# A change to a kernel

A Trainium2 kernel in raw Bass. Each change is traced through the code before it is run; then its result is given, and at the end why.

## The inputs

From the reference program:

~~~python
kernel_name = 'mk_sandwich_d2_jaxref_r8_255d4e'
~~~

The reference program's inputs, by name, type and shape:

~~~text
L0_attn_hidden_states: float32 [2, 1024, 256]
L0_attn_slope_rate: float32 [16, 1, 1]
L0_attn_w_qkv: float32 [6144, 256]
L0_attn_w_gate: float32 [2048, 256]
L0_attn_w_out: float32 [256, 2048]
L0_attn_norm_w: float32 [2048]
L0_ffn_gate_w: float32 [16, 256]
L0_ffn_w_gate_up: float32 [16, 256, 352]
L0_ffn_w_down: float32 [16, 176, 256]
L0_ffn_shared_gate_up: float32 [256, 704]
L0_ffn_shared_down: float32 [352, 256]
L1_attn_Wq: float32 [256, 256]
L1_attn_bq: float32 [256]
L1_attn_Wk: float32 [256, 32]
L1_attn_bk: float32 [32]
L1_attn_Wv: float32 [256, 32]
L1_attn_bv: float32 [32]
L1_attn_Wo: float32 [256, 256]
L1_attn_bo: float32 [256]
L1_ffn_w_gate_up: float32 [2048, 256]
L1_ffn_w_down: float32 [256, 1024]
~~~

## The kernel

This version passes the check below. Parts that the changes do not touch are left out, as marked.

~~~python
import math
import numpy as np
import concourse.bass as bass
from concourse import mybir
from concourse.alu_op_type import AluOpType as ALU
from contextlib import ExitStack
F32 = mybir.dt.float32
F32R = mybir.dt.float32r
BF16, F16 = mybir.dt.bfloat16, mybir.dt.float16
I32 = mybir.dt.int32
ACT = mybir.ActivationFunctionType
AX = mybir.AxisListType
P = 128
BATCH, SEQ, HID = 2, 1024, 256
TOK = BATCH * SEQ
TT = TOK // P
KT = HID // P
SEG = 512
# ... lines 19 to 24 left out
DMA = 16
# ... lines 26 to 34 left out
class Scope:
# ... lines 36 to 53 left out
    def sb(self, name, shape, dt=F32):
        if name in self.row_names:
            first, self.row_used = self.row_used, self.row_used + math.prod(shape[1:])
            part = self.row[:, first:self.row_used]
            if len(shape) == 4:
                part = part.rearrange("p (a b c) -> p a b c", a=shape[1], b=shape[2])
            return part
# ... lines 61 to 118 left out
class Norms:
# ... lines 120 to 233 left out
    def dve_first(self, dve, chain, arrived):
        at = slice(TPS, 2 * TPS)
        for j in range(TPS):
            dve.wait_ge(arrived[j], DMA)
# ... lines 238 to 304 left out
class AttentionOutput:
# ... lines 306 to 332 left out
        at = self.columns(g)
# ... lines 334 to 337 left out
        at = self.columns(g)
# ... lines 339 to 342 left out
        at = self.columns(g)
# ... lines 344 to 347 left out
        at = self.columns(g)
        act.wait_ge(self.spread_ready, g + 1)
        act.activation(self.root[:, at], self.spread[:, at], ACT.Sqrt).then_inc(self.root_ready, 1)
    def pe_turn(self, pe, g, banks):
        pe.wait_ge(self.spread_ready, g + 1)
        for half in range(2):
            for i in range(2):
                for f in range(KT):
                    at = slice((2 * half + i) * P, (2 * half + i + 1) * P)
                    last = pe.transpose(banks[half][:, i * HID + f * P:i * HID + (f + 1) * P], self.keep.acc[:, g, f, at], self.keep.ident[:])
            last.then_inc(self.back, 1)
    def act_take(self, act, g, banks):
        act.wait_ge(self.factor_ready, g + 1)
        for half in range(2):
            act.wait_ge(self.back, 2 * g + half + 1)
            for i in range(2):
                t = g * TPS + 2 * half + i
                last = act.activation(self.y[:, t, :], banks[half][:, i * HID:(i + 1) * HID], ACT.Copy, scale=self.factor[:, t:t + 1])
            last.then_inc(self.y_ready, 1)
def linear_attention(nc, keep, x, slope, w_pairs, wout_pairs, norm_w, output, after):
    with Scope(nc, "lin") as c:
# ... lines 369 to 373 left out
        two = lambda n, dt=F32: c.sb(n, [P, 2, SEG], dt)
# ... lines 375 to 384 left out
        q_mm, k_mm, v_mm, g_mm, t_mm, s_mm, d_mm, o_mm, w_mm = (sem(n + "_mm") for n in "qkvgtsdow")
# ... lines 386 to 400 left out
        def pe_pass(pe, hp, first, last_pass=False):
# ... lines 402 to 424 left out
            for seg in range(SEGS):
# ... lines 426 to 453 left out
                for b in range(2):
# ... lines 455 to 464 left out
                    last.then_inc(v_mm, 1)
# ... lines 466 to 526 left out
        HALVES = (slice(0, 512), slice(512, 1024))
# ... lines 528 to 543 left out
        def act_split(act, hp):
            act.wait_ge(raw_in, DMA * (hp + 1))
            for half in HALVES:
                act.activation(w_hi[:, :, half], raw[:, :, half], ACT.Copy).then_inc(w_hi_done, 1)
# ... lines 548 to 550 left out
        def act_pass(act, hp, first, last):
            for seg in range(SEGS):
# ... lines 553 to 561 left out
                for b in range(2):
                    act.wait_ge(v_mm, 2 * t + 1 + b)
# ... lines 564 to 623 left out
        def dve_split_half(dve, hp, n):
            dve.wait_ge(w_hi_done, 2 * hp + 1 + n)
            half = HALVES[n]
            dve.tensor_tensor(w_lo[:, :, half], raw[:, :, half], w_hi[:, :, half].bitcast(F32), ALU.subtract).then_inc(w_lo_done, 1)
# ... lines 628 to 630 left out
        def accumulate(dve, t, seg):
            for f in range(KT):
                dve.wait_ge(w_mm, 2 * t + 1 + f)
                part = keep.acc[:, seg, f, :]
                dve.tensor_tensor(part, part, bank[4 + f][:], ALU.add).then_inc(acc_sb, 1)
        def dve_pass(dve, hp, first, last, chain, norms_chain=None):
            for seg in range(SEGS):
# ... lines 638 to 658 left out
                if closing:
# ... lines 660 to 663 left out
                    after.dve_late_stats(dve, norms_chain, "y", seg - 1, lambda half: dve.wait_ge(output.y_ready, 2 * seg - 1 + half))
# ... lines 665 to 703 left out
        def pool_pass(pool, hp, first, last=False):
            for seg in range(SEGS):
# ... lines 706 to 712 left out
                part = keep.squares[:, seg * SEG:(seg + 1) * SEG]
                for a in range(2):
# ... lines 715 to 718 left out
                    pool.tensor_tensor(part, part, sq[:, a, :], ALU.add).then_inc(squares_sb, 1)
# ... lines 720 to 814 left out
class Affine:
# ... lines 816 to 821 left out
    def statistics(self, dve, chain, tiles, g, half):
        js = (2 * half, 2 * half + 1)
# ... lines 824 to 848 left out
class AddNorm:
# ... lines 850 to 854 left out
    def statistics(self, dve, chain, g, half):
        self.affine.statistics(dve, chain, self.y[:, g * TPS:(g + 1) * TPS, :], g, half)
# ... lines 857 to 870 left out
        a, at = self.affine, slice(2 * h, 2 * h + 2)
# ... lines 872 to 921 left out
class TurnNorm:
# ... lines 923 to 926 left out
    def statistics(self, dve, chain, g, half):
        self.affine.statistics(dve, chain, self.keep.x[:, g * TPS:(g + 1) * TPS, :], g, half)
# ... lines 929 to 964 left out
class Signals:
    NAMES = ("up_hi", "up_lo", "g_mm", "u_mm")
    def __init__(self, nc, c):
        self.made = {n: c.sem(f"ffn_{n}") for n in self.NAMES}
        with ExitStack() as sooner:
            self.q3 = sooner.enter_context(nc.sbuf_tensor("window_q3", [P, RR, WPAIRS, 4, WIN], F32))
            self.q2 = sooner.enter_context(nc.sbuf_tensor("window_q2", [P, REP, WPAIRS * WIN], F32))
# ... lines 972 to 1165 left out
        after = AddNorm(c, keep, "after", y, None, keep.last_added)
# ... lines 1167 to 1317 left out
        self.before, self.every = c.sb("before", [P, P], BF16), c.sb("every", [P, P], BF16)
# ... lines 1319 to 1342 left out
        made, upto, before = self.made, self.upto, self.before
# ... lines 1344 to 1435 left out
        left, one, weight = ((self.score, self.ones[:, 0], self.keep.weight1), (self.rest, self.ones[:, 1], self.keep.weight2))[n]
# ... lines 1437 to 1471 left out
        both = rest.rearrange("p (b t) e -> p b t e", b=1).broadcast_to([P, 2, TT, NE])
# ... lines 1473 to 1664 left out
def experts(nc, keep, expert_down, tokens_x, sorted_y):
    y, output, norms, w_up, w_down, gate_w, expert_up = keep.route
    with Scope(nc, "route") as c:
# ... lines 1668 to 1679 left out
        with nc.Block() as block:
# ... lines 1681 to 1710 left out
            def _(dve):
                chain = Chain(dve, own)
                norms.dve_late_stats(dve, chain, "x", L - 1)
                norms.dve_late_stats(dve, chain, "y", L, lambda half: dve.wait_ge(output.y_ready, 2 * L + half + 1))
# ... lines 1715 to 1810 left out
def moe_keep(keep, c):
# ... lines 1812 to 1817 left out
    keep.arrived = [c.sem(f"arrived{t}") for t in range(TT)]
    keep.xs_in = [c.sem(f"xs_in{b}") for b in range(4)]
    keep.k_moved = [c.sem(f"k_moved{b}") for b in range(BATCH)]
# ... lines 1821 to 1827 left out
WH, WD, WG, WIN = 16, 16, 2, 32
REP = WH // WG
STEP = WIN // 2
USED = SEQ // WIN * STEP + STEP
WPAIRS = SEQ // WIN // 2
GD = WG * WD
RR = REP // 4
class WindowWeights:
    def __init__(self, c):
# ... lines 1837 to 1840 left out
        self.bq, self.bkv = sb("bq", [P, RR]), sb("bkv", [2 * GD, 1])
        self.zero, self.arrived, self.split_hi, self.split_lo = (c.sem(n) for n in ("wkv_zero", "win_arrived", "win_split_hi", "win_split_lo"))
    def sp_load(self, sp, w):
        loads = [(self.wq[:], w["Wq"].rearrange("(k p) n -> p k n", p=P))]
        loads += [(self.wkv[:, :, n * GD:(n + 1) * GD], w[name].rearrange("(k p) n -> p k n", p=P)) for n, name in enumerate(("Wk", "Wv"))]
        loads += [(self.bkv[n * GD:(n + 1) * GD, :], w[name]) for n, name in enumerate(("bk", "bv"))]
# ... lines 1847 to 1850 left out
        for to, source in loads:
            sp.dma_start(to, source).then_inc(self.arrived, DMA)
    def pool_zero(self, pool):
        pool.memset(self.wkv[:], 0.0).then_inc(self.zero, 1)
    def act_high(self, act):
        act.wait_ge(self.arrived, self.loads * DMA)
# ... lines 1857 to 1864 left out
PER_BATCH = TT // BATCH
class GroupNorm:
# ... lines 1867 to 1881 left out
    def part(self, k, i):
# ... lines 1883 to 1899 left out
    def dve_apply(self, dve, k, tiles, done):
        dve.wait_ge(self.affine_ready[k], 1)
        for i in tiles:
            dve.tensor_scalar(self.part(k, i), self.source(k)[:, self.tiles[i], :], self.mean_var[k][:, i, 0:1], self.scale[k][:, i:i + 1],
                              ALU.subtract, ALU.mult).then_inc(done, 1)
    def act_apply(self, act, k, tiles):
        act.wait_ge(self.affine_ready[k], 2)
        for i in tiles:
            act.activation(self.part(k, i), self.source(k)[:, self.tiles[i], :], ACT.Identity,
# ... lines 1909 to 1941 left out
    def dve_x_by_tile(self, dve, chain):
        for i in range(self.n + 1):
            if i < self.n:
                dve.wait_ge(self.z_ready["y"], i + 1)
                xs = self.keep.x[:, self.tiles[i], :]
                dve.tensor_tensor(xs, xs, self.part("y", i), ALU.add).then_inc(self.added, 1)
# ... lines 1948 to 1959 left out
    def pe_turn(self, pe, banks):
        for j in range(TPS):
            self.pe_wait_x(pe, j)
            for k in range(KT):
                last = pe.transpose(banks[k][:, j * P:(j + 1) * P], self.part("x", j)[:, k * P:(k + 1) * P], self.keep.ident[:])
                if j == TPS - 1:
                    last.then_inc(self.turned, 1)
    def pe_turn_tail(self, pe, bank):
        self.pe_wait_x(pe, TPS)
        for k in range(KT):
            last = pe.transpose(bank[:, k * TAIL_ROWS:(k + 1) * TAIL_ROWS], self.part("x", TPS)[0:TAIL_ROWS, k * P:(k + 1) * P],
# ... lines 1971 to 1973 left out
        at, _ = self.columns()
# ... lines 1975 to 1983 left out
        at, _ = self.columns()
# ... lines 1985 to 1988 left out
        at = self.columns()[1]
# ... lines 1990 to 1992 left out
    keep.sorted_y = sorted_y
def window_attention(nc, keep, y, weights, before, turn, fetched, signals, w):
    with Scope(nc, "tail") as c:
        sb = c.sb
        sorted_y = keep.sorted_y
        q3, q2 = signals.q3, signals.q2
        sb("rest_of_split", [P, 256])
        bank = signals.bank
        net = Swiglu(nc, c, keep, y, bank, SHARED, SHARED_EARLY, keep.shared)
        net.split_before = True
        ffn = Swiglu(nc, Room(c, signals, False), keep, y, bank, FFN, 0, SwigluWeights(Room(c, signals, False), FFN, fetched, signals.first, True), True)
        oP = sb("oP", [P, BATCH, RR, WPAIRS * 2 * WIN])
        spare = sb("spare", [P, TPS, HID])[:]
        own, pool_own, taken = c.sem("own"), c.sem("pool_own"), c.sem("taken")
        turned = bank[6:8]
        turn.banks = turned
        RING, AHEAD = 8, 3
        got = keep.acc[:].rearrange("p s k t -> p (s k t)").rearrange("p (b r f) -> p b r f", b=2, r=RING)
        z = {"y": [spare, before.z[:, 0:1, :]], "x": [turn.z, before.z[:, 1:2, :]]}
        power, powered, table = sb("power", [P, USED_TILES]), c.sem("powered"), sb("table", [P, 1])
        zero, zero_made = sb("zero", [P, 1]), c.sem("zero_made")
        used = [GroupNorm(c, f"used{b}", keep, y, list(range(b * PER_BATCH, b * PER_BATCH + USED_TILES)), z, True, power, True, (2, 3) if b == 0 else ()) for b in range(BATCH)]
        rest = [GroupNorm(c, f"rest{b}", keep, y, list(range(b * PER_BATCH + USED_TILES, (b + 1) * PER_BATCH)), z, False, power) for b in range(BATCH)]
        ORDER = [t for group in used + rest for t in group.tiles]
        STEPS = [(g, j) for g in range(SHARED_EARLY, SEGS) for j in range(net.J)]
        arrived = keep.arrived
        wq_hi, wq_lo, wkv_hi, wkv_lo = weights.wq_hi, weights.wq_lo, weights.wkv_hi, weights.wkv_lo
        wo, bo, bq, bkv = weights.wo, weights.bo, weights.bq, weights.bkv
        qT = sb("qT", [P, BATCH, RR, USED])
        kvT = keep.squares[0:2 * GD, 0:BATCH * USED].rearrange("p (b t) -> p b t", b=BATCH)
        k2 = keep.more.rearrange("p (h g n) -> p h g n", h=2, g=WG)
        VS = 2 * GD + 2 * WG
        v2 = sb("v2", [P, BATCH, WPAIRS, VS])
        vdup = oP[:, 1].rearrange("p r n -> p (r n)").rearrange("p (m h g k) -> p m h g k", m=WPAIRS, h=2, g=WG)
        less, prob = ([a[:, x, :] for x in range(2)] for a in (net.silu, net.h))
        pT, raw_o = [sb(f"pT{x}", [P, SEG])[:] for x in range(2)], [sb(f"raw_o{x}", [P, 4, VS])[:] for x in range(2)]
        most, inv = ([sb(f"{n}{x}", [P, SEG // WIN]) for x in range(2)] for n in ("most", "inv"))
        o = [sb(f"o{x}", [P, 4 * 2 * GD])[:] for x in range(2)]
        k_zero, v_zero, v_one = keep.k_zero, keep.v_zero, keep.v_one
        vdup_sb, oP_sb = (c.sem(n) for n in ("vdup", "oP"))
        q3_sb = [c.sem(f"q3_{n}") for n in range(BATCH * RR)]
        q_mm, kv_mm, v_mm, q_sb, kv_sb, v_sb = (c.sem(n) for n in ("q_mm", "kv_mm", "v_mm", "q_sb", "kv_sb", "v_sb"))
        s_mm, most_sb, less_sb, prob_sb, t_mm, pT_sb, o_mm, raw_o_sb, inv_sb, o_sb, y_mm, y_sb = (
            c.sem(n) for n in ("s_mm", "most", "less", "prob", "t_mm", "pT", "o_mm", "raw_o", "inv", "o", "y_mm", "y_done"))
        k_moved, q_moved = keep.k_moved, [c.sem(f"q_moved{n}") for n in range(BATCH * RR)]
        HALF = USED // 2
        JOBS = [(b, rr, mq) for b in range(BATCH) for mq in range(4) for rr in range(RR)]
        NJ, NB = len(JOBS), len(JOBS) // BATCH
        kv_bank, q_bank, v_bank, tail_bank = (bank[0:2], turned), (bank[2:4], turned), (bank[5], bank[7]), (bank[2], bank[5])
        rows = lambda b, half, n=1: slice(b * 2 * GD + half * GD, b * 2 * GD + (half + n) * GD)
        by_window = lambda a: a.rearrange("p (w k) -> p w k", k=WIN)
        spread_w = lambda a: a.rearrange("p (w o) -> p w o", o=1).broadcast_to([P, SEG // WIN, WIN])
        pair = lambda n: JOBS[n][0] * TT // 4 + JOBS[n][2]
        PARTS = (slice(0, 4), slice(4, WPAIRS))
        def arranged(n, part):
            b, rr = n // RR, n % RR
            return (q3[rows(b, 0, 2), rr, PARTS[part]].rearrange("p m r q -> p r m q"),
                    q2[rows(b, 0, 2), rr * 4:rr * 4 + 4, :].rearrange("p r (m q) -> p r m q", q=WIN)[:, :, PARTS[part], :])
        def move_q(eng, b, rr, rs):
            eng.wait_ge(q_sb, 2 * (b * RR + rr) + 2)
            for r in rs:
                for half in range(2):
                    eng.dma_start(q2[rows(b, half), rr * 4 + r, :],
                                  qT[r * GD:(r + 1) * GD, b, rr, half * STEP:half * STEP + WPAIRS * WIN]).then_inc(q_moved[b * RR + rr], DMA)
        def value_blocks(b):
            for half in range(2):
                for g in range(WG):
                    at = (half * WG + g) * WIN
                    col = half * GD + g * WD
                    yield (v2[at:at + WIN, b, :, col:col + WD],
                           v_bank[b][at:at + WIN, :].rearrange("p (m n) -> p m n", n=GD)[:, :, g * WD:(g + 1) * WD])
        with nc.Block() as block:
            @block.sync
            def _(sp):
                weights.sp_load(sp, w)
                sp.wait_ge(k_zero, 1)
                for b in range(BATCH):
                    sp.wait_ge(kv_sb, 2 * b + 2)
                    for half in range(2):
                        for g in range(WG):
# ... lines 2073 to 2085 stand in the diff
                chain = Chain(pool, pool_own)
                weights.pool_zero(pool)
                for norm in (before, turn):
                    pool.memset(norm.affine.power[:], -0.5).then_inc(norm.affine.powered, 1)
                pool.memset(zero[:], 0.0).then_inc(zero_made, 1)
                pool.memset(power[:], -0.5).then_inc(powered, 1)
                pool.wait_ge(powered, 1)
# ... lines 2093 to 2098 stand in the diff
                        pool.wait_ge(taken, n - RING + 1)
                    if n >= AHEAD:
                        pool.wait_ge(arrived[ORDER[n - AHEAD]], 2 * DMA)
                    for x, slot in enumerate((keep.slot1, keep.slot2)):
                        pool.indirect_dma_start(out=got[:, x, n % RING, :], out_offset=None, in_=sorted_y,
                                                in_offset=bass.IndirectOffsetOnAxis(ap=slot[:, t:t + 1], axis=0)).then_inc(arrived[t], DMA)
                    if n == 5:
                        a.pool_scale(pool, chain, "y")
                    if n == 6:
                        a.pool_scale(pool, chain, "x")
                c0.pool_scale(pool, chain, "y")
                for n in range(NJ):
                    pool.wait_ge(raw_o_sb, n + 1)
                    pool.wait_ge(inv_sb, n + 1)
                    if n >= 2:
                        pool.wait_ge(oP_sb, n - 1)
                    pool.tensor_tensor(o[n % 2].rearrange("p (j i d) -> p j i d", j=4, d=WD), raw_o[n % 2][:, :, 0:2 * GD].rearrange("p j (i d) -> p j i d", d=WD),
                                       inv[n % 2][:].rearrange("p (j i o) -> p j i o", j=4, o=1).broadcast_to([P, 4, 2 * WG, WD]), ALU.mult).then_inc(o_sb, 1)
                    if n == 3:
                        c1.pool_scale(pool, chain, "y")
                    if n == 4:
                        c0.add(pool)
                    if n == 5:
                        a.pool_shift_x(pool)
                    if n == 6:
                        before.affine.scale_and_shift(pool, chain, 0)
                    if n == 7:
                        b.pool_shift_x(pool)
                    if n == 8:
                        c1.add(pool)
                    if n == 10:
                        turn.affine.scale_and_shift(pool, chain, 0)
            @block.vector
            def _(dve):
                chain = Chain(dve, own)
                (a, b), (c0, c1) = used, rest
                def weigh(group, *places):
                    for i in places:
                        t = group.tiles[i]
                        n = ORDER.index(t)
                        if t // TPS >= SHARED_EARLY:
                            dve.wait_ge(net.y_sb, 2 * (t // TPS - SHARED_EARLY + 1))
                        dve.wait_ge(arrived[t], 2 * DMA)
                        chain.link(dve.scalar_tensor_tensor(y[:, t, :], got[:, 0, n % RING, :], keep.weight1[:, t:t + 1], y[:, t, :], ALU.mult, ALU.add))
                        dve.scalar_tensor_tensor(y[:, t, :], got[:, 1, n % RING, :], keep.weight2[:, t:t + 1], y[:, t, :], ALU.mult, ALU.add).then_inc(taken, 1)
                        dve.wait_ge(taken, n + 1)
                        group.dve_stats(dve, chain, "y", i)
                def arrange(n, part):
                    dve.wait_ge(q_moved[n], 8 * DMA)
                    to, source = arranged(n, part)
                    dve.tensor_copy(to, source).then_inc(q3_sb[n], 1)
                weigh(a, 0)
                net.dve_product(dve, *STEPS[0])
                weigh(a, 1, 2)
                net.dve_product(dve, *STEPS[1])
                net.dve_product(dve, *STEPS[2])
                weigh(a, 3, 4)
                a.dve_known(dve, chain, "y")
                net.dve_product(dve, *STEPS[3])
                a.dve_x_scaled(dve, chain)
                net.dve_product(dve, *STEPS[4])
                a.dve_apply(dve, "x", a.by_dve, a.z_dve)
                net.dve_product(dve, *STEPS[5])
                weights.dve_low(dve)
                a.dve_low(dve, turned)
                a.dve_low_tail(dve, tail_bank[0])
                dve.wait_ge(v_zero, 1)
                for i in range(2 * WG):
                    dve.memset(v2[i * WIN:(i + 1) * WIN, :, :, 2 * GD + i:2 * GD + i + 1], 1.0).then_inc(v_one, 1)
                weigh(b, 0, 1)
                weigh(b, 2, 3, 4)
                b.dve_known(dve, chain, "y")
                b.dve_x_scaled(dve, chain)
                for i in range(NJ + 7):
                    if i < NJ:
                        x = i % 2
                        scores = by_window(bank[x][:])
                        dve.wait_ge(s_mm, i + 1)
                        dve.tensor_reduce(most[x][:], scores, AX.X, ALU.max).then_inc(most_sb, 1)
                        dve.wait_ge(most_sb, i + 1)
                        if i >= 2:
                            dve.wait_ge(prob_sb, i - 1)
                        dve.tensor_tensor(by_window(less[x]), scores, spread_w(most[x][:]), ALU.subtract).then_inc(less_sb, 1)
                    if i == NJ - 3:
                        dve.wait_ge(a.shifted, a.n)
                        before.add(dve, 0)
                    if i == NJ - 2:
# ... lines 2186 to 2193 stand in the diff
                    if 2 <= i < 5:
                        weigh(c0, i - 2)
                    if i == 4:
                        c0.dve_known(dve, chain, "y")
                    if 5 <= i < 8:
                        weigh(c1, i - 5)
                    if i == 7:
                        c1.dve_known(dve, chain, "y")
                    if 4 <= i < NJ + 4:
                        n = i - 4
                        dve.wait_ge(raw_o_sb, n + 1)
                        if n >= 2:
                            dve.wait_ge(o_sb, n - 1)
                        dve.reciprocal(inv[n % 2][:].rearrange("p (j i) -> p j i", j=4), raw_o[n % 2][:, :, 2 * GD:VS]).then_inc(inv_sb, 1)
                    if 5 <= i < NJ + 5:
                        n = i - 5
                        bb, rr, mq = JOBS[n]
                        dve.wait_ge(o_sb, n + 1)
                        if bb and mq == 0 and rr == 0:
                            dve.wait_ge(v_mm, BATCH)
                        dve.transpose(oP[:, bb, rr, mq * 4 * 2 * WIN:(mq + 1) * 4 * 2 * WIN], o[n % 2]).then_inc(oP_sb, 1)
                    if i == NB - 1:
                        arrange(RR, 0)
                        arrange(RR, 1)
                    if 7 <= i and JOBS[i - 7][1] == RR - 1:
                        t = pair(i - 7)
                        if t % 4 >= 2:
                            dve.wait_ge(rest[t // 4].z_ready["y"], rest[t // 4].n)
                        dve.wait_ge(y_mm, t + 1)
                        dve.tensor_tensor(y[:, 2 * t:2 * t + 2, :], bank[5][:].rearrange("p (a f) -> p a f", a=2),
                                          bo[:].rearrange("p (o f) -> p o f", o=1).broadcast_to([P, 2, HID]), ALU.add).then_inc(y_sb, 1)
                        if t < 2:
                            dve.wait_ge(y_sb, t + 1)
                            before.statistics(dve, chain, 0, t)
                    if i == NJ - 1:
                        dve.wait_ge(s_mm, NJ)
                        ffn.dve_low_up(dve, 0)
                    if i == NJ + 1:
                        ffn.dve_low_up(dve, 1)
                    if i == NJ + 3:
                        turn.dve_low(dve, 0)
                    if i == NJ + 4:
                        for half in range(2):
                            before.statistics(dve, chain, 1, half)
                    if i == NJ + 6:
                        ffn.dve_low_up(dve, 2)
            @block.scalar
            def _(act):
                (a, b), (c0, c1) = used, rest
                def take_kv(b):
                    for n in range(2):
                        act.wait_ge(kv_mm, 2 * b + n + 1)
                        act.activation(kvT[:, b, n * HALF:(n + 1) * HALF], kv_bank[b][n][0:2 * GD, 0:HALF], ACT.Identity, bias=bkv[:, 0:1]).then_inc(kv_sb, 1)
                def take_q(b, rr):
                    for n in range(2):
                        i = (b * RR + rr) * 2 + n
                        act.wait_ge(q_mm, i + 1)
# ... lines 2251 to 2258 stand in the diff
                            last = act.activation(vdup[GD:2 * GD, :, half, g, :], v, ACT.Copy)
                    last.then_inc(vdup_sb, 1)
                def values(b):
                    act.wait_ge(v_one, 2 * WG)
                    act.wait_ge(v_mm, b + 1)
                    for to, source in value_blocks(b):
                        last = act.activation(to, source, ACT.Copy)
                    last.then_inc(v_sb, 1)
                def arrange(n, part):
                    act.wait_ge(q_moved[n], 8 * DMA)
                    to, source = arranged(n, part)
                    act.activation(to, source, ACT.Copy).then_inc(q3_sb[n], 1)
                net.act_step(act, *STEPS[0])
                net.act_step(act, *STEPS[1])
                weights.act_high(act)
                net.act_step(act, *STEPS[2])
                act.wait_ge(zero_made, 1)
                act.activation(k2, zero[:, 0:1].rearrange("p (h g n) -> p h g n", h=1, g=1).broadcast_to([P, 2, WG, WPAIRS * WIN]), ACT.Copy).then_inc(k_zero, 1)
                net.act_step(act, *STEPS[3])
                flat_v = v2[:].rearrange("p b m n -> p (b m n)")
                act.activation(flat_v, zero[:, 0:1].broadcast_to([P, BATCH * WPAIRS * VS]), ACT.Copy).then_inc(v_zero, 1)
                net.act_step(act, *STEPS[4])
                net.act_output(act, SHARED_EARLY)
                net.act_step(act, *STEPS[5])
                a.act_apply(act, "x", (0, 1, 4))
                a.act_high(act, turned)
                a.act_high_tail(act, tail_bank[0])
                net.act_output(act, SEGS - 1)
                take_kv(0)
# ... lines 2288 to 2299 stand in the diff
                        b.act_apply(act, "x", range(b.n))
                    if i == 2:
                        b.act_high(act, turned)
                        b.act_high_tail(act, tail_bank[1])
                    if i == 4:
                        take_kv(1)
                    if i in (5, 6):
                        take_q(1, i - 5)
                    if i == 5:
                        duplicate(1)
                    if i == 7:
                        values(1)
                    if i < NJ:
                        act.wait_ge(less_sb, i + 1)
# ... lines 2314 to 2321 stand in the diff
                        if n >= 2:
                            act.wait_ge(o_mm, n - 1)
                        act.activation(pT[n % 2], bank[2 + n % 2][:], ACT.Copy).then_inc(pT_sb, 1)
                    if 3 <= i < NJ + 3:
                        n = i - 3
                        act.wait_ge(o_mm, n + 1)
                        if n >= 2:
                            act.wait_ge(inv_sb, n - 1)
                            act.wait_ge(o_sb, n - 1)
                        act.activation(raw_o[n % 2].rearrange("p j v -> p (j v)"), bank[4][:, 0:4 * VS], ACT.Copy).then_inc(raw_o_sb, 1)
                    if i == 6:
                        c0.act_apply(act, "y", range(c0.n))
                    if i == 10:
                        act.wait_ge(c0.added, c0.adds())
                        c1.act_apply(act, "y", range(c1.n))
                    if i == NB - 1:
                        arrange(RR + 1, 0)
                        arrange(RR + 1, 1)
                    if i == NB + 3:
                        before.act_apply(act, 0)
                    if i == NB + 4:
                        for n in range(BATCH * RR):
                            act.wait_ge(q3_sb[n], 2)
                        ffn.act_high_up(act, 0)
                    if i in (NB + 5, NB + 6):
                        ffn.act_high_up(act, i - NB - 4)
                    if i == NJ - 1:
                        act.activation(table[:], power[:, 0:1], ACT.Silu)
                    if i == NJ:
                        turn.act_apply(act, 0)
                    if i == NJ + 2:
                        turn.act_high(act, 0)
            @block.tensor
            def _(pe):
                def project(to, w_hi, w_lo, cols, b, n):
                    toks = slice(b * SEQ + n * HALF, b * SEQ + (n + 1) * HALF)
                    for f in range(KT):
                        last = three_passes(nc, to[:, 0:HALF], (w_hi[:, f, cols], w_lo[:, f, cols]),
                                            (keep.xT_hi[:, f, toks], keep.xT_lo[:, f, toks]), f == 0, f == KT - 1)
                    return last
                def project_kv(b):
                    pe.wait_ge(used[b].high if b == 0 else used[b].low, KT + 1)
                    pe.wait_ge(weights.split_lo, 2)
                    for n in range(2):
                        toks = slice(b * SEQ + n * HALF, b * SEQ + (n + 1) * HALF)
                        to = kv_bank[b][n][:, 0:HALF]
                        for f in range(KT):
                            nc.tensor.matmul(to, wkv_hi[:, f, 0:P], keep.xT_hi[:, f, toks], start=f == 0, stop=False)
                            nc.tensor.matmul(to, wkv_lo[:, f, 0:P], keep.xT_hi[:, f, toks], start=False, stop=False)
                        if b == n == 0:
                            pe.wait_ge(used[b].low, KT + 1)
                        for f in range(KT):
                            last = nc.tensor.matmul(to, wkv_hi[:, f, 0:P], keep.xT_lo[:, f, toks], start=False, stop=f == KT - 1)
                        last.then_inc(kv_mm, 1)
                def project_q(b, rr):
                    for n in range(2):
                        i = (b * RR + rr) * 2 + n
                        if rr:
                            pe.wait_ge(q_sb, i - 1)
                        elif b:
# ... lines 2382 to 2388 stand in the diff
                        last = pe.transpose(v_bank[b][:, m * GD:(m + 1) * GD], vdup[GD:2 * GD, m, :, :, :].rearrange("p h g k -> p (h g k)"),
                                            keep.ident[GD:2 * GD, GD:2 * GD])
                    last.then_inc(v_mm, 1)
                for n, step in enumerate(STEPS):
                    net.pe_up(pe, *step)
                    if n >= 2:
                        net.pe_down(pe, *STEPS[n - 2])
                net.pe_down(pe, *STEPS[-2])
                used[0].pe_turn(pe, turned)
                pe.wait_ge(net.product_sb, len(STEPS) - 1)
                used[0].pe_turn_tail(pe, tail_bank[0])
                net.pe_down(pe, *STEPS[-1])
                project_kv(0)
                for rr in range(RR):
                    project_q(0, rr)
                pe.wait_ge(net.y_sb, 2 * (SEGS - SHARED_EARLY))
                turn_v(0)
                for i in range(NJ + 7):
                    if i < NJ:
                        b, rr, mq = JOBS[i]
                        if i % NB == 0:
                            pe.wait_ge(k_moved[b], 4 * DMA)
                        if mq < 2:
                            pe.wait_ge(q3_sb[b * RR + rr], mq + 1)
                        if i < 2:
                            pe.wait_ge(kv_sb, 2)
                        else:
                            pe.wait_ge(less_sb, i - 1)
                        for j in range(4):
                            at = slice((mq * 4 + j) * WIN, (mq * 4 + j + 1) * WIN)
                            last = pe.matmul(bank[i % 2][:, j * P:(j + 1) * P].rearrange("p (a k) -> p a k", k=WIN), q3[rows(b, 0, 2), rr, mq * 4 + j].rearrange("p r q -> p (r q)"),
                                             k2[rows(b, 0, 2), :, :, at].rearrange("p a g k -> p (a g) k"), start=True, stop=True)
                        last.then_inc(s_mm, 1)
                    if 2 <= i < NJ + 2:
                        n = i - 2
                        pe.wait_ge(prob_sb, n + 1)
                        if n == 0:
                            pe.wait_ge(q_sb, 2 * RR)
                        if n >= 2:
                            pe.wait_ge(pT_sb, n - 1)
                        for j in range(4):
                            last = pe.transpose(bank[2 + n % 2][:, j * P:(j + 1) * P], prob[n % 2][:, j * P:(j + 1) * P], keep.ident[:])
                        last.then_inc(t_mm, 1)
                    if 3 <= i < NJ + 3:
                        n = i - 3
                        b, rr, mq = JOBS[n]
                        pe.wait_ge(pT_sb, n + 1)
                        pe.wait_ge(v_sb, b + 1)
                        if n >= 1:
                            pe.wait_ge(raw_o_sb, n)
                        for j in range(4):
# ... lines 2440 to 2446 stand in the diff
                        used[1].pe_turn_tail(pe, tail_bank[1])
                    if i == 3:
                        project_kv(1)
                    if i in (4, 5):
                        project_q(1, i - 4)
                    if i == 6:
                        turn_v(1)
                    if i == NJ + 2:
                        turn.pe_turn(pe, 0)
                    if 6 <= i < NJ + 6 and JOBS[i - 6][1] == RR - 1:
                        n = i - 6
                        b, t = JOBS[n][0], pair(n)
                        pe.wait_ge(oP_sb, n + 1)
                        if t == 0:
                            pe.wait_ge(used[1].low, KT + 1)
                        else:
                            pe.wait_ge(y_sb, t)
                        for a in range(2):
                            tile = JOBS[n][2] * 2 + a
                            for rr in range(RR):
                                last = pe.matmul(bank[5][:, a * HID:(a + 1) * HID], oP[:, b, rr, tile * P:(tile + 1) * P], wo[:, rr, :],
                                                 start=rr == 0, stop=rr == RR - 1)
                        last.then_inc(y_mm, 1)
                    if i == NJ + 3:
                        pe.wait_ge(less_sb, NJ)
                        pe.wait_ge(pT_sb, NJ)
                        pe.wait_ge(turn.low, KT)
                        ffn.pe_up(pe, 0, 0)
                    if i == NJ + 5:
                        ffn.pe_up(pe, 0, 1)
def lay_out_window(Wq, bq, Wk, bk, Wv, bv, Wo, bo):
    return {"Wq": Wq, "bq": np.ascontiguousarray(bq.reshape(RR, P).T), "Wk": Wk, "bk": bk.reshape(GD, 1),
            "Wv": Wv, "bv": bv.reshape(GD, 1), "Wo": Wo, "bo": bo}
def build_program(nc, a, out, tokens_x, sorted_y):
    keep = Keep()
    with Scope(nc, "keep") as whole:
        allocate(nc, keep, whole)
        moe_keep(keep, whole)
        y = whole.sb("y", [P, TT, HID])
        with Scope(nc, "linear_out") as c:
            keep.acc, keep.squares = c.sb("acc", [P, SEGS, KT, SEG]), c.sb("squares", [P, TOK])
            output = AttentionOutput(c, keep, y)
            normed = keep.acc[:].rearrange("p s k t -> p (s k t)").rearrange("p (t f) -> p t f", f=HID)
            after = Norms(c, keep, "after", y, None, normed)
            linear_attention(nc, keep, a["x"], a["slope"], a["wp"], a["wop"], a["nw"], output, after)
            with Scope(nc, "window") as c_window:
                window = WindowWeights(c_window)
                with Scope(nc, "shared") as c_shared:
                    keep.shared = SwigluWeights(c_shared, SHARED)
                    with Scope(nc, "experts_up") as c_up:
                        keep.expert_up, keep.expert_up_in = c_up.sb("expert_up", [P, NE, KT, 2 * INNER]), c_up.sem("expert_up_in")
                        close_attention_and_route(nc, keep, y, output, after, a["shared_gate_up"], a["shared_down"], a["gw"], tokens_x, a["wgu"])
                        experts(nc, keep, a["wdn"], tokens_x, sorted_y)
                    combine_and_norm(nc, keep, sorted_y, y, window, a)
                before, turn = AddNorm(c_window, keep, "before", y), TurnNorm(c_window, keep, "turn", c_window.sb("turn_z", [P, TPS, HID])[:])
                fetched = Fetched(c_window, FFN, keep.acc[:].rearrange("p s k t -> p (s k t)"), keep.squares[:])
                signals = Signals(nc, c_window)
                window_attention(nc, keep, y, window, before, turn, fetched, signals, a)
                feed_forward(nc, keep, y, before, turn, fetched, signals, out.rearrange("b (t p) f -> p (b t) f", p=P))
def kernel(L0_attn_hidden_states, L0_attn_slope_rate, L0_attn_w_qkv, L0_attn_w_gate, L0_attn_w_out, L0_attn_norm_w,
           L0_ffn_gate_w, L0_ffn_w_gate_up, L0_ffn_w_down, L0_ffn_shared_gate_up, L0_ffn_shared_down,
           L1_attn_Wq, L1_attn_bq, L1_attn_Wk, L1_attn_bk, L1_attn_Wv, L1_attn_bv, L1_attn_Wo, L1_attn_bo,
           L1_ffn_w_gate_up, L1_ffn_w_down):
    import concourse.bacc as bacc
    from concourse.bass_utils import run_bass_kernel_spmd
    arrays = {
        "x": L0_attn_hidden_states, "slope": L0_attn_slope_rate,
        **lay_out_linear(L0_attn_w_qkv, L0_attn_w_gate, L0_attn_w_out, L0_attn_norm_w),
        **lay_out_moe(L0_ffn_gate_w, L0_ffn_w_gate_up, L0_ffn_w_down),
        "shared_gate_up": L0_ffn_shared_gate_up, "shared_down": L0_ffn_shared_down,
        **lay_out_window(L1_attn_Wq, L1_attn_bq, L1_attn_Wk, L1_attn_bk, L1_attn_Wv, L1_attn_bv, L1_attn_Wo, L1_attn_bo),
        "ffn_up": L1_ffn_w_gate_up.T, "ffn_down": L1_ffn_w_down.T,
    }
    arrays = {f"in_{n}": np.ascontiguousarray(v) for n, v in arrays.items()}
    nc = bacc.Bacc("TRN2", target_bir_lowering=False, num_devices=1)
    a = {n[3:]: nc.dram_tensor(n, v.shape, mybir.dt.from_np(v.dtype), kind="ExternalInput").ap() for n, v in arrays.items()}
    out = nc.dram_tensor("out", (BATCH, SEQ, HID), F32, kind="ExternalOutput").ap()
    tokens_x = nc.dram_tensor("tokens_x", (TOK, HID), F32).ap()
    sorted_y = nc.dram_tensor("sorted_y", (SLOTS, HID), F32).ap()
    build_program(nc, a, out, tokens_x, sorted_y)
    return run_bass_kernel_spmd(nc, [arrays], core_ids=[0]).results[0]["out"]
~~~

## The check

Each version is built for the chip and then run in the instruction-level simulator with its race detector on. The run must end, and the outputs must be finite and agree with the reference within bounds. A version can fail by a data race, a semaphore race, a deadlock, NaN or inf, wrong values, a read of memory that it has not written, or a refusal by the build. The simulator fills memory that was never written with NaN and refuses most reads of bytes that still belong to an earlier tile.

## Change 1, to the kernel above

~~~diff
--- before.py
+++ after.py
@@ -2073,13 +2073,13 @@
                             at = b * 2 * GD + half * GD + g * WD
                             sp.dma_start(k2[at:at + WD, half, g, :], kvT[g * WD:(g + 1) * WD, b, half * STEP:half * STEP + WPAIRS * WIN]).then_inc(k_moved[b], DMA)
                     for rr in range(RR):
-                        move_q(sp, b, rr, (0, 1) if b == rr == 0 else range(4))
+                        move_q(sp, b, rr, range(4) if b else (0, 1))
                 sp.wait_ge(taken, TT)
                 for n in range(BATCH * RR):
                     sp.wait_ge(q_moved[n], 8 * DMA)
                 for b in range(BATCH):
                     sp.wait_ge(k_moved[b], 4 * DMA)
-                sp.wait_ge(vdup_sb, BATCH)
+                sp.wait_ge(vdup_sb, 2 * WG + 1)
                 fetched.load(sp, w["ffn_up"], w["ffn_down"])
             @block.gpsimd
             def _(pool):
@@ -2093,6 +2093,11 @@
                 (a, b), (c0, c1) = used, rest
                 for n, t in enumerate(ORDER):
                     if n == BATCH * USED_TILES:
+                        pool.wait_ge(kv_sb, 2)
+                        for half in range(2):
+                            v = kvT[GD:2 * GD, 0, half * STEP:half * STEP + WPAIRS * WIN].rearrange("p (m k) -> p m k", k=WIN)
+                            for g in range(WG):
+                                pool.tensor_copy(vdup[GD:2 * GD, :, half, g, :], v).then_inc(vdup_sb, 1)
                         b.pool_scale(pool, chain, "y")
                         b.pool_scale(pool, chain, "x")
                     if n >= RING:
@@ -2186,8 +2191,6 @@
                         dve.wait_ge(before.added, 1)
                         for half in range(2):
                             turn.statistics(dve, chain, 0, half)
-                    if i == 0:
-                        arrange(0, 1)
                     if i == 2:
                         b.dve_low(dve, turned)
                         b.dve_low_tail(dve, tail_bank[1])
@@ -2251,8 +2254,7 @@
                         act.activation(qT[:, b, rr, n * HALF:(n + 1) * HALF], q_bank[b][n][:, 0:HALF], ACT.Identity, bias=bq[:, rr:rr + 1]).then_inc(q_sb, 1)
                 def duplicate(b):
                     act.wait_ge(kv_sb, 2 * b + 2)
-                    if b:
-                        act.wait_ge(v_mm, b)
+                    act.wait_ge(v_mm, b)
                     for half in range(2):
                         v = kvT[GD:2 * GD, b, half * STEP:half * STEP + WPAIRS * WIN].rearrange("p (m k) -> p m k", k=WIN)
                         for g in range(WG):
@@ -2288,12 +2290,14 @@
                 take_q(0, 0)
                 move_q(act, 0, 0, (2, 3))
                 take_q(0, 1)
-                duplicate(0)
-                arrange(0, 0)
+                move_q(act, 0, 1, (2, 3))
                 act.wait_ge(powered, 1)
                 act.activation(table[:], power[:, 0:1], ACT.Exp)
+                arrange(0, 0)
                 values(0)
-                arrange(1, 0)
+                for part in range(2):
+                    arrange(1, part)
+                arrange(0, 1)
                 for i in range(NJ + 4):
                     if i == 1:
                         act.wait_ge(a.turned, KT + 1)
@@ -2314,8 +2318,6 @@
                         if i >= 2:
                             act.wait_ge(t_mm, i - 1)
                         act.activation(prob[i % 2], less[i % 2], ACT.Exp, scale=float(WD) ** -0.5).then_inc(prob_sb, 1)
-                    if i == 2:
-                        arrange(1, 1)
                     if 2 <= i < NJ + 2:
                         n = i - 2
                         act.wait_ge(t_mm, n + 1)
@@ -2382,7 +2384,7 @@
                             pe.wait_ge(kv_sb, 2 * b + n + 1)
                         project(q_bank[b][n], wq_hi, wq_lo, slice(rr * P, (rr + 1) * P), b, n).then_inc(q_mm, 1)
                 def turn_v(b):
-                    pe.wait_ge(vdup_sb, b + 1)
+                    pe.wait_ge(vdup_sb, 2 * WG + b)
                     if b:
                         pe.wait_ge(q_sb, 2 * BATCH * RR)
                     for m in range(WPAIRS):
@@ -2440,7 +2442,7 @@
                             last = pe.matmul(bank[4][:, j * VS:(j + 1) * VS], pT[n % 2][:, j * P:(j + 1) * P], v2[:, b, mq * 4 + j, :],
                                              start=True, stop=True)
                         last.then_inc(o_mm, 1)
-                    if i == 1:
+                    if i == 2:
                         pe.wait_ge(used[0].low, KT + 1)
                         used[1].pe_turn(pe, turned)
                         pe.wait_ge(v_sb, 1)
~~~

### Trace

1. Hunks in order.
 - SP `move_q`: batch 0 now sends r = 0, 1 for both rr, batch 1 all four (q2, `q_moved`).
 - SP's closing wait on `vdup_sb` goes from 2 to 2*WG+1 = 5.
 - Pool at n == 10: waits `kv_sb` 2, then four `tensor_copy` from kvT into vdup, each +1 on `vdup_sb`.
 - DVE drops `arrange(0, 1)` at i == 0.
 - ACT `duplicate(b)` always waits `v_mm` b.
 - ACT prologue: `duplicate(0)` removed, `move_q(act, 0, 1, (2, 3))` added, all batch 0 arranges placed before the loop.
 - ACT drops `arrange(1, 1)` at i == 2.
 - PE `turn_v` waits 4+b in place of b+1.
 - PE turns batch 1's x (banks 6, 7 and 5) at i == 2 in place of i == 1.

2. Constants: WG = 2, WD = 16, GD = 32, REP = 8, RR = 2, WPAIRS = 16, STEP = 16, USED = 528. Group a runs over places 0 to 4, so USED_TILES = 5 and BATCH * USED_TILES = 10.

3. Does `q_moved` still reach 8*DMA? For n = 0 and n = 1, SP sends r 0, 1 over two halves, four DMAs, and ACT sends r 2, 3, four more: 8. For n = 2, 3 SP sends eight. The r sets are disjoint, so no q2 row is written twice. ACT's new move waits `q_sb` 2*1+2 = 4, which its own `take_q(0, 1)` has just raised; the DMA therefore reads qT after completion. Counts agree.

4. Are the Pool copies legal? The Trainium skill's GPSIMD page bars PSUM only; kvT lies in `keep.squares` and vdup in oP, both SBUF. Output `vdup[32:64, :, half, g, :]` is 32 x 16 x 32; the source is 512 columns split as m 16, k 32. The columns are 0..511 or 16..527, within 528. oP[:, 1] holds 2*1024 = 2048 elements and vdup needs 16*2*2*32 = 2048. Input and output share partitions 32..63, and the copies do not read one another, so cores running apart do no harm. Legal.

5. Who writes kvT first? ACT's `take_kv(0)` writes two halves of 264 columns with +1 each; Pool waits for 2. ACT's later `take_kv(1)` writes kvT[:, 1], disjoint columns. SP's `fetched.load` may overwrite squares, but it waits `vdup_sb` 5, which needs all four Pool copies plus the one from `duplicate(1)`. Closed by that new constant.

6. Could different increments meet a wait on `vdup_sb`? Pool supplies 1..4. ACT's `duplicate(1)` adds the fifth only after `v_mm` 1, which comes from `turn_v(0)`, which waits 4. So 4 can only mean the four Pool copies, and 5 means `duplicate(1)` is complete. `turn_v(1)` waits 5, and SP waits 5. The write-after-read on vdup is ordered by the same `v_mm` 1. DVE's transposes into oP[:, 1] wait `v_mm` 2. Counts line up.

7. Can Pool's early write to vdup hit another user of oP? `kv_sb` 2 follows PE's `project_kv(0)`, which is issued after every `net.pe_down`, and ACT's `take_kv(0)` follows both `net.act_output` calls. The buffer has its own `sb("oP", ...)`; how Scope places it is left out. No printed line gives a conflicting owner at that point.

8. Does Pool's wait for `kv_sb` 2 form a cycle? By n == 10 gathers 0..9 have been issued and both `a.pool_scale` calls made. `take_kv(0)` needs PE's `project_kv(0)`, which needs `used[0].low`, `split_lo` and net work. DVE's `a.dve_low` precedes `weigh(b, ...)`; ACT's `a.act_high` precedes `take_kv(0)`. None needs `b.pool_scale` or gather 10. DVE's `weigh(b, ...)` uses gathers 5..9, already issued; then `b.dve_x_scaled` can depend on Pool, which has got past by then. At n = 15 Pool waits `taken` 8, met by groups a and b. No cycle.

9. Does the ACT prologue block? `arrange(0, 0)` needs q_moved[0], from SP and ACT. SP needs `k_zero` and `kv_sb` 2, both earlier on ACT. `values(0)` needs `v_one` 4, issued by DVE before `weigh(b, ...)`, and `v_mm` 1, from `turn_v(0)`, now fed by Pool. `arrange(1, 0)`, `arrange(1, 1)` need q_moved[1], whose SP half waits `q_sb` 4. None needs PE's loop. Pool's path to `turn_v(0)` is step 8. It drains.

10. Are q3 waits still right? PE's trips are i = 0 (rr 0, mq 0) q3_sb[0] >= 1; i = 1 (rr 1) q3_sb[1] >= 1; i = 2 q3_sb[0] >= 2; i = 3 q3_sb[1] >= 2. ACT alone now raises each, part 0 before part 1, on a strict FIFO. Part 0 covers windows 0..3, exactly mq 0; part 1 covers 4..15. PE reading mq 0 while ACT writes part 1 touches other windows. mq 2 and 3 follow the wait of 2 in PE order. For batch 1 nothing changes, and ACT's NB+4 wait for 2 each still holds.

11. Does moving the turn to PE i == 2 deadlock against ACT and DVE? PE at i = 2 first needs `less_sb` 1, `prob_sb` 1 and `q_sb` 4, all from trip 0 or earlier. Then it turns, with x from ACT's `b.act_apply` at i == 1. ACT at i == 2 enters `b.act_high` before its less wait; it has already given prob 0 and 1. DVE at i = 2 needs `s_mm` 3, issued by PE before its turn, and `prob_sb` 1, and only afterwards runs `b.dve_low`. PE at i = 3 needs `less_sb` 2, `prob_sb` 2 and `pT_sb` 1; the last comes from ACT's trip 2 after `act_high`, which PE has already served. `project_kv(1)` at i == 3 then waits `used[1].low`. All advance.

12. Bank conflicts after the move: banks 6, 7 are protected by `used[0].low` KT+1 and bank 5 by `v_sb` 1, both waits moved with the block. Projection into 6, 7 still waits `used[1].low`. The first output matmul into bank 5, at i = 7 for n = 1, waits the same `low`. The transposes into bank 2 at i = 2 no longer have the i == 1 wait ahead of them, but `project_kv(0)` already waited `used[0].low` KT+1, and `q_sb` 4 covers the later reader. Closed.

13. Removed DVE arrange: its q_moved[0] wait goes with it. Its q3 bytes are now ACT's, q2 reuse is held by SP's q_moved waits and ACT's q3 waits, and the printed DVE work does not use q2 for batch 0. ACT's Copy after the Exp load is safe, since the ScalarE page says every set holds copy.

14. No fault is found. The riskiest new access is Pool's read of kvT and write of vdup under a shared count; `pool.wait_ge(kv_sb, 2)`, the waits of 4 and 5, and `act.wait_ge(v_mm, b)` order it. The forecast is a pass, with Scope's unprinted placement as residual risk.

Verdict before the run: it passes the check (chance of passing: 87 in 100).

### Result

The version failed with a data race.

~~~text
RaceCondition: Serialization hazard (Pool instruction with Q7 core 2 reading SBUF partitions 32-47 then Pool instruction with Q7 core 0 reading SBUF partitions 32-47): the earlier instruction completes at semaphore $111 >= 32 and engine Pool has only waited for $111 >= 0 when the current instruction issues; two Q7 cores both reading, or both writing, the same 16 SBUF partitions at the same time can corrupt data and hang the Pool engine (seen on trn2 hardware). Make the Pool engine wait for the earlier instruction's completion before it issues the current one.
Earlier instruction:
I-8952 :  PL DMACopy out=[dt.float32@linear_out_row_set+3840:[[8192, 128], [1, 256]]] in=[dt.float32@sorted_y_set:[[256, 5120], [1, 256]], dt.int32@keep_slots_set+26:[[32, 128], [1, 1]], R[Pool_last_index_8950]] queue=qPoolDynamic mode=Copy oob_is_err=True cce_op=AluOpType.bypass single_packet=False ant_dge_precooked=False  update:S[keep_arrived10]+=16
Current instruction:
I-8970 :  PL TensorCopy wait:S[tail_kv_sb]>=2 out=[dt.float32@tail_oP_set+133120:[[4096, 32], [128, 16], [1, 32]]] in=[dt.float32@linear_out_row_set+266240:[[8192, 32], [1, 512]]]  update:S[tail_vdup]++1
~~~

## Why change 1 failed

Another version passed the same check. Against the failing version:

~~~diff
--- before.py
+++ after.py
@@ -2093,11 +2093,14 @@
                 (a, b), (c0, c1) = used, rest
                 for n, t in enumerate(ORDER):
                     if n == BATCH * USED_TILES:
+                        for t_ahead in ORDER[n - AHEAD:n]:
+                            pool.wait_ge(arrived[t_ahead], 2 * DMA)
                         pool.wait_ge(kv_sb, 2)
                         for half in range(2):
                             v = kvT[GD:2 * GD, 0, half * STEP:half * STEP + WPAIRS * WIN].rearrange("p (m k) -> p m k", k=WIN)
                             for g in range(WG):
                                 pool.tensor_copy(vdup[GD:2 * GD, :, half, g, :], v).then_inc(vdup_sb, 1)
+                        pool.wait_ge(vdup_sb, 2 * WG)
                         b.pool_scale(pool, chain, "y")
                         b.pool_scale(pool, chain, "x")
                     if n >= RING:
~~~

The message names both instructions. The earlier one is a gather into offset 3840 = 2048 + 7 * 256, so x = 1 and n = 7. There t = ORDER[7] = 10, and its offsets come from `slot[:, t:t + 1]` on all 128 partitions, of which Q7 core 2 reads 32 to 47. The current one is `pool.tensor_copy(vdup[GD:2 * GD, :, half, g, :], v)`. Its source `kvT[GD:2 * GD, ...]` starts at partition 32, so there core 0 reads 32 to 47.

At n = 10 the copies stand ahead of that trip's `arrived` wait. The last such wait, at n = 9, was for `ORDER[6]`. Gathers 7, 8 and 9 are therefore unwaited; `pool.wait_ge(kv_sb, 2)` orders none of them.

The repair waits `arrived[t_ahead]` to 32 for `ORDER[7:10]`, both gathers of each tile, which is a real ordering and cures the reported pair. The added `pool.wait_ge(vdup_sb, 2 * WG)` likely does the same for the copies against later Pool instructions starting at partition 0, such as the next gathers.

The rule, two cores both reading or both writing the same 16 partitions, comes from the message, which reports corruption and Pool hangs on trn2. A chip can be harmed if the two overlap; that was not run.

The trace in hindsight. Step 4 went wrong: "Input and output share partitions 32..63, and the copies do not read one another, so cores running apart do no harm." It compared the four copies only with each other. They share one start partition, so their core map does agree; their Pool neighbours were never compared.

Step 8 came close with "gathers 0..9 have been issued" but used this only to look for a cycle. Issued was not separated from complete.

The printed `arrived[ORDER[n - AHEAD]]` with AHEAD = 3 gives completion only through gather 6 when the copies issue, and `kvT[GD:2 * GD, ...]` shows a start of 32 against `slot[:, t:t + 1]` from 0. Step 14 rightly named Pool's read of kvT as the riskiest new access, but falsely held that `pool.wait_ge(kv_sb, 2)` and the `vdup_sb` counts order it; they do not order it against the gathers in flight. Those counts, and the bank, deadlock and q3 steps, hold on recount. In the passing kernel `duplicate(0)` ran on ACT, so these Pool copies did not exist.

To carry over. When work moves to Pool on operands that start above partition 0, map each Q7 core to its partitions from that start. Then check that a Pool wait or an explicit Pool drain orders it after the completion of every earlier Pool instruction whose different map has two cores both reading, or both writing, the same 16 partitions, gathers in flight included.
